# A change to a kernel

A Trainium2 kernel in raw Bass. Each change is traced through the code before it is run; then its result is given, and at the end why.

## The inputs

From the reference program:

~~~python
kernel_name = 'mk_vit_tower_cls_d1_tok_img1024_r4_4e689e'
~~~

The reference program's inputs, by name, type and shape:

~~~text
x: float32 [128, 3, 168, 168]
cls_tok: float32 [1, 1, 256]
L0_tok_pixel_masks: float32 [4, 1, 168, 168]
L0_tok_conv_w: float32 [256, 3, 14, 14]
L0_tok_class_emb: float32 [256]
L0_tok_la_ln_q_g: float32 [256]
L0_tok_la_ln_q_b: float32 [256]
L0_tok_la_wq: float32 [256, 256]
L0_tok_la_ln_kv_g: float32 [256]
L0_tok_la_ln_kv_b: float32 [256]
L0_tok_la_wkv: float32 [256, 512]
L0_tok_la_proj_w: float32 [256, 256]
L0_tok_la_proj_b: float32 [256]
L0_tok_ga_ln_q_g: float32 [256]
L0_tok_ga_ln_q_b: float32 [256]
L0_tok_ga_wq: float32 [256, 256]
L0_tok_ga_ln_kv_g: float32 [256]
L0_tok_ga_ln_kv_b: float32 [256]
L0_tok_ga_wkv: float32 [256, 512]
L0_tok_ga_proj_w: float32 [256, 256]
L0_tok_ga_proj_b: float32 [256]
L0_tok_mod_w: float32 [256, 256]
L0_tok_mod_b: float32 [256]
L0_ffn_w_router: float32 [256, 16]
L0_ffn_w_fc: float32 [16, 256, 128]
L0_ffn_w_gate: float32 [16, 256, 128]
L0_ffn_w_proj: float32 [16, 128, 256]
~~~

## The kernel

This version passes the check below. Parts that the changes do not touch are left out, as marked.

~~~python
from contextlib import ExitStack
import concourse.bass as bass
from concourse import mybir
F32 = mybir.dt.float32
I32 = mybir.dt.int32
F32R = mybir.dt.float32r
ALU = mybir.AluOpType
ACT = mybir.ActivationFunctionType
AX_X = mybir.AxisListType.X
P = 128
EPS = 1e-5
IMGS, CH, IMG, PS, CS = 128, 3, 168, 14, 3
C = 256
HEADS, DH = 8, 32
SIDE = IMG // PS // CS
WIN = SIDE * SIDE
KEYS = CS * CS
PIX = CH * PS * PS
KFULL = PIX // P
KREST = PIX - KFULL * P
KPAD = -(-KREST // 16) * 16
GI = 8
NG = IMGS // GI
GW = GI * WIN
GT = GW * KEYS
BLKS = ((0, 44 * KEYS), (44 * KEYS, 42 * KEYS), (86 * KEYS, 42 * KEYS))
NB = len(BLKS)
NPR = 3 * (KFULL + 1)
AHEAD, CONV_C, CONV_D = 8, 36, 21
TW = P // KEYS
TT = TW * KEYS
NTT = -(-GW // TW)
W0 = [min(TW * t, GW - TW) for t in range(NTT)]
TH = NTT * HEADS
QUADS = [range(i, min(i + 4, NTT)) for i in range(0, NTT, 4)]
SCALE = C ** -0.5
TOK = WIN + 2
TI = 7
R = TI * TOK
NT = -(-IMGS // TI)
LASTR = (IMGS - (NT - 1) * TI) * TOK
E, CAP, H = 16, 2, 128
TS = TI * CAP
SLOTS = NT * TS
ES = E * TS
EH = ES // 2
NEG = 1e30
COLS = ("la_ln_q_g", "la_ln_q_b", "la_ln_kv_g", "la_ln_kv_b", "la_proj_b",
        "ga_ln_q_g", "ga_ln_q_b", "ga_ln_kv_g", "ga_ln_kv_b", "class_emb")
def tower(nc, a, out):
    with ExitStack() as ctx:
        stack = ctx
        def sb(name, shape, dt=F32):
            return stack.enter_context(nc.sbuf_tensor(name, shape, dt))
        def sem(name):
            return ctx.enter_context(nc.semaphore(name))
        scratch = nc.dram_tensor("tower_rows", [IMGS * TOK, C], F32, kind="Internal").ap()
        scratch_img = scratch.rearrange("(b t) c -> b t c", t=TOK)
        ident = sb("ident", [P, P])
        mean_ones = sb("mean_ones", [P, P])
        own_window = sb("own_window", [P, TW])
        own_image = sb("own_image", [P, GI])
        own_seq = sb("own_seq", [P, TI])
        same_seq = sb("same_seq", [P, R])
        earlier = sb("earlier", [P, R])
# ... lines 66 to 69 left out
        router = sb("router", [P, 2, E])
        col_vectors = sb("col_vectors", [P, len(COLS), 2])
        cols = {n: col_vectors[:, i, :] for i, n in enumerate(COLS)}
        KEPT_ROWS = ("mod_b", "class_emb", "ga_proj_b")
        rows = {n: sb("row_" + n, [P, C]) for n in KEPT_ROWS}
# ... lines 75 to 99 left out
        v_bias = sb("v_bias", [P, 2])
        pe_t = sb("pe_t", [P, 2, 2, GT])
        red_sum = sb("red_sum", [P, 2, 2, P])
        red_hat = sb("red_hat", [P, C])
        red_hat_t = sb("red_hat_t", [P, 2, P])
        q_t = sb("q_t", [P, 2, P])
        stats = sb("stats", [P, NTT, 6])
        tok_var = sb("tok_var", [P, 3, NTT])
        rstd = sb("rstd", [P, NTT])
        st6 = sb("st6", [P, 2, 6])
        mv = sb("mv", [P, 2])
        score = sb("score", [P, NTT, HEADS])
        soft = sb("soft", [P, TW, KEYS])
        attn = sb("attn", [P, NTT, HEADS])
        lo_t = sb("lo_t", [P, 2, P])
        lo_part = sb("lo_part", [P, 2, P])
        with ExitStack() as stack:
            w_conv = sb("w_conv", [P, KFULL + 1, C])
            wkv = sb("wkv", [P, 2, 2 * C])
            gwkv = sb("gwkv", [P, 2, 2 * C])
            gwq = sb("gwq", [P, 2, C])
            gwk_fold = sb("gwk_fold", [P, 2, C])
            gq_block = sb("gq_block", [P, 2, HEADS])
            SETUP_ROWS = ("la_ln_kv_g", "ga_ln_kv_g")
            rows.update({n: sb("row_" + n, [P, C]) for n in SETUP_ROWS})
        stack = phase1
        tok = sb("tok", [P, NTT, C])
        qk = sb("qk", [P, 2, HEADS, P])
        ctxv = sb("ctxv", [P, 2, HEADS, P])
        masked = sb("masked", [P, 2, 4 * HEADS, TW])
        spread = sb("spread", [P, TH, TW])
        phase1.close()
        stack = ctx
        w_gate = sb("w_gate", [P, E, 2, H])
        w_fc = sb("w_fc", [P, E, 2, H])
        w_proj = sb("w_proj", [P, E, C])
        xb = sb("xb", [P, 2, NT, E, TS])
        h_rows = sb("h_rows", [P, NT, C])
        n_rows = sb("n_rows", [P, NT, C])
        logit = sb("logit", [P, NT, E])
        hot = sb("hot", [P, 2, NT, E])
        gt1 = sb("gt1", [P, NT, E])
        gt2 = sb("gt2", [P, NT, E])
        gt3 = sb("gt3", [P, NT, E])
        take = sb("take", [P, NT * E, CAP])
        give = sb("give", [P, NT * E, CAP])
        gate_col = sb("gate_col", [P, NT])
        stat6 = sb("stat6", [P, NT, 6])
        row_mv = sb("row_mv", [P, NT, 2])
        row_var = sb("row_var", [P, NT])
        row_rstd = sb("row_rstd", [P, NT])
        row_shift = sb("row_shift", [P, NT])
        s_slots = sb("s_slots", [P, 4, R])
        soft2 = sb("soft2", [P, 4, 3])
        nt_t = sb("nt_t", [P, 3, 2, R])
        h_t = sb("h_t", [P, 3, 2, R])
        disp = sb("disp", [P, 2, E, TI, CAP])
        comb = sb("comb", [P, 2, E, TI, CAP])
        comb_t = sb("comb_t", [P, 2, 2, R])
        o_rows = sb("o_rows", [P, 2, 2, C])
        hid = sb("hid", [P, 2, 2, SLOTS])
        y_rows = sb("y_rows", [P, 2, C])
        ps = ctx.enter_context(nc.psum_tensor("ps", [P, 8, 512], F32))
        masks_made = sem("masks_made")
        conv_w_in = sem("conv_w_in")
        weights_in = sem("weights_in")
        w_split = sem("w_split")
        raw_in = [sem(f"raw_in_{j}") for j in range(NB)]
        hi_made = sem("hi_made")
        lo_made = sem("lo_made")
        conv_done = sem("conv_done")
        conv_moved = sem("conv_moved")
        pe_front, pe_main, pe_tail = sem("pe_front"), sem("pe_main"), sem("pe_tail")
        act_front, act_main, act_tail = sem("act_front"), sem("act_main"), sem("act_tail")
# ... lines 174 to 177 left out
        group_kept = sem("group_kept")
        patch_out = sem("patch_out")
        cls_out = sem("cls_out")
        pre, pre_v = sem("pre"), sem("pre_v")
        cls_exp, cls_moved, cls_gathered = sem("cls_exp"), sem("cls_moved"), sem("cls_gathered")
        ffn_in, pad_zero = sem("ffn_in"), sem("pad_zero")
        h_in = [sem(f"h_in_{i}") for i in range(3)]
        rows_normal = [sem("even_rows_normal"), sem("odd_rows_normal")]
        h_turned, h_turned_moved = sem("h_turned"), sem("h_turned_moved")
# ... lines 187 to 190 left out
        logits_done = sem("logits_done")
        p2v = sem("p2v")
        gate_exp, ranked = sem("gate_exp"), sem("ranked")
        disp_made, disp_done, disp_moved = sem("disp_made"), sem("disp_done"), sem("disp_moved")
        up_done, silu_done, hid_done = sem("up_done"), sem("silu_done"), sem("hid_done")
        down_done, down_moved = sem("down_done"), sem("down_moved")
        comb_made, outs_turned, comb_moved = sem("comb_made"), sem("outs_turned"), sem("comb_moved")
        outs_moved, y_done, y_made = sem("outs_moved"), sem("y_done"), sem("y_made")
        out_sem = [sem("out_even"), sem("out_odd")]
        block = ctx.enter_context(nc.Block())
        def mpn(ap):
            return ap.rearrange("(m p) n -> p m n", p=P)
        LASTW = GW - W0[-2]
        CTX_FILLS = ((0, 0), (0, 1), (0, 2), (1, 0), (1, 1))
        NR = 11
        PF, PM, PT = 5, 5, 4
        AF, AM, AT = 5, 1, 4
        RED_HAT = 1 + 5 + NR + 1
        DF = RED_HAT + 2
        QUAD0 = 4 * 2 + 1
        SCORED = NTT + 2 * len(QUADS) + 5 + NR + 1
        SUBTRACTED = SCORED + 2
        SOFTMAXED = SUBTRACTED + 3
        SPREAD = SOFTMAXED + 2
        DM = SPREAD
        LOCAL, PATCHED = 1, 7
        DT = 8
        W_SPLIT = 4
        SQ_DONE = 4 + 2 * 5 + 2 + 3 + 3
        QHAT_DONE = SQ_DONE + 1 + NR + 3
        GQ_DONE = QHAT_DONE + HEADS
        SETUP_V = GQ_DONE + 2
        CLASS_V = SETUP_V + NR
        MASKS = 8 + 8 + 2 + E
        W_DMAS = 8 + len(KEPT_ROWS) + len(SETUP_ROWS) + 1
        LOTS = (range(0, 4), range(4, 11), range(11, NT))
        LATE = 4
        LOT_KNOWN = [sum(2 * len(lot) + 2 + NR for lot in LOTS[:i + 1]) for i in range(len(LOTS))]
        LOT_KNOWN[-1] += 2 * (LATE - 3)
        LN2_DONE = 2 * NT + len(LOTS) * (2 + NR) + 2 * NT + 2 + NR
        GATE_MAX = LN2_DONE + 3
        HOT_DONE = GATE_MAX + 3 + 5 + 1 + 5
        def lot_of(t):
            return next(i for i, lot in enumerate(LOTS) if t in lot)
        def normals(ln, t):
            return ln * len(range(t % 2, NT, 2)) + t // 2 + 1
        def cls_ctx_move(move, k, *args):
            move(ctxv[:, k // 2, :, 64 * (k % 2):64 * (k % 2) + 64].rearrange("p h (g b) -> p g h b", b=GI),
                 ps[:, 1 + k, :].rearrange("p (g h b) -> p g h b", g=NG // 2, h=HEADS), *args).then_inc(cls_moved, 1)
        cls_spread = spread[:, :, :].rearrange("p a w -> p (a w)")[:, 0:NG * HEADS * GI]\
            .rearrange("p (a b) -> p a b", b=GI)
        @block.sync
        def _(sp):
            def load(g, j):
                c, n = BLKS[j]
                if not isinstance(g, int) or g >= 1:
                    sp.wait_ge(lo_made, g * NB - NB + j + 1)
                src = a["x"][g] if isinstance(g, int) else a["x"][bass.ds(g, 1)].rearrange("o k t -> (o k) t")
                sp.dma_start(x_raw[:, 0:KFULL, c:c + n],
                             src[0:KFULL * P, c:c + n].rearrange("(k p) t -> p k t", p=P)).then_inc(raw_in[j], 16)
                sp.dma_start(x_raw[0:KPAD, KFULL, c:c + n], src[KFULL * P:KFULL * P + KPAD, c:c + n])\
                    .then_inc(raw_in[j], 16)
            def store(g):
                sp.wait_ge(dve_tail, g * DT + PATCHED)
                sp.dma_start(scratch_img[bass.ds(g * GI, GI), 1:1 + WIN, :], patch[:, :]).then_inc(patch_out, 16)
            for j in range(NB):
                load(0, j)
            sp.dma_start(scratch_img[:, 0:1, :], a["cls_tok"].broadcast_to([IMGS, 1, C])).then_inc(patch_out, 16)
            for g in (1, 2, 3):
                for j in range(NB):
                    load(g, j)
            with sp.Fori(1, NG - 3) as g:
                store(g - 1)
                for j in range(NB):
                    load(g + 3, j)
            for g in range(NG - 3, NG + 1):
                store(g - 1)
                if g == NG - 1:
                    sp.wait_ge(conv_done, NG * 2 * NB)
                    sp.dma_start(w_gate[:, :, :, :], a["w_gate"].rearrange("e (m p) h -> p e m h", p=P))\
                        .then_inc(ffn_in, 16)
                    sp.dma_start(w_fc[:, :, :, :], a["w_fc"].rearrange("e (m p) h -> p e m h", p=P))\
                        .then_inc(ffn_in, 16)
                    sp.dma_start(w_proj[:, :, :], a["w_proj"].rearrange("e h c -> h e c")).then_inc(ffn_in, 16)
            sp.wait_ge(pre_v, CLASS_V + 9)
            sp.wait_ge(patch_out, 16 + 16 * NG)
            sp.dma_start(scratch_img[:, 1 + WIN, :], patch[:, :]).then_inc(cls_out, 16)
            sp.wait_ge(cls_out, 16)
            sp.wait_ge(pad_zero, 1)
            for i, lot in enumerate(LOTS):
                for t in lot:
                    n = R if t < NT - 1 else LASTR
                    sp.dma_start(h_rows[0:n, t, :], scratch[t * R:t * R + n, :]).then_inc(h_in[i], 16)
            for t in range(NT):
                sp.wait_ge(y_made, t + 1)
                n = R if t < NT - 1 else LASTR
                sp.dma_start(out[t * R:t * R + n, :], y_rows[0:n, t % 2, :]).then_inc(out_sem[t % 2], 16)
            sp.wait_ge(out_sem[0], 16 * ((NT + 1) // 2))
            sp.wait_ge(out_sem[1], 16 * (NT // 2))
        @block.gpsimd
        def _(pool):
            pool.memset(ident[:, :], 0.0).then_inc(masks_made, 1)
            pool.memset(mean_ones[:, :], 1.0 / C).then_inc(masks_made, 1)
            for m in (own_window, own_image, own_seq, same_seq):
                pool.memset(m[:, :], 1.0).then_inc(masks_made, 1)
            pool.memset(gq_block[:, :, :], 0.0).then_inc(masks_made, 1)
            n = 7
            pool.wait_ge(masks_made, n)
            pool.affine_select(out=ident[:, :], in_=ident[:, :], compare_op=ALU.not_equal, fill=1.0, base=0,
                               pattern=[[-1, P]], channel_multiplier=1).then_inc(masks_made, 1)
            n += 1
            for m, size, pat in ((own_window, KEYS, [[-KEYS, TW]]), (own_image, WIN, [[-WIN, GI]]),
                                 (own_seq, TOK, [[-TOK, TI]]), (same_seq, TOK, [[-TOK, TI], [0, TOK]])):
                up = [[-s, k] for s, k in pat]
                pool.affine_select(out=m[:, :], in_=m[:, :], compare_op=ALU.is_ge, fill=0.0, base=0,
                                   pattern=pat, channel_multiplier=1).then_inc(masks_made, 1)
                n += 1
                pool.wait_ge(masks_made, n)
                pool.affine_select(out=m[:, :], in_=m[:, :], compare_op=ALU.is_ge, fill=0.0, base=size - 1,
                                   pattern=up, channel_multiplier=-1).then_inc(masks_made, 1)
                n += 1
                pool.wait_ge(masks_made, n)
            pool.affine_select(out=earlier[:, :], in_=same_seq[:, :], compare_op=ALU.is_ge, fill=0.0, base=-1,
                               pattern=[[1, R]], channel_multiplier=-1).then_inc(masks_made, 1)
            pool.tensor_scalar(neg_mask[:, :], same_seq[:, :], -1.0, NEG, ALU.add, ALU.mult).then_inc(masks_made, 1)
            for e in range(E):
                pool.memset(rank_w[:, e:e + 1], float(E - e)).then_inc(masks_made, 1)
            n += 2 + E
            assert n == MASKS
            def split_lo(g, j):
                c, n = BLKS[j]
                pool.wait_ge(hi_made, g * NB + j + 1)
                pool.tensor_tensor(x_lo[:, 0:KFULL, c:c + n], x_raw[:, 0:KFULL, c:c + n],
                                   x_hi[:, 0:KFULL, c:c + n].bitcast(F32), ALU.subtract)
                pool.tensor_tensor(x_lo[0:KREST, KFULL, c:c + n], x_raw[0:KREST, KFULL, c:c + n],
                                   x_hi[0:KREST, KFULL, c:c + n].bitcast(F32), ALU.subtract).then_inc(lo_made, 1)
            for j in range(NB):
                split_lo(0, j)
            with pool.Fori(1, NG) as g:
                for j in range(NB):
                    split_lo(g, j)
            pool.wait_ge(pre_v, CLASS_V + 9)
            pool.memset(h_rows[:, NT - 1, :], 0.0).then_inc(pad_zero, 1)
            for t in range(0, NT, 2):
                pool.wait_ge(p2v, LOT_KNOWN[lot_of(t)])
                pool.tensor_scalar(n_rows[0:R, t, :], h_rows[0:R, t, :], row_mv[0:R, t, 0:1], row_rstd[0:R, t:t + 1],
                                   ALU.subtract, ALU.mult).then_inc(rows_normal[0], 1)
            pool.wait_ge(p2v, LN2_DONE)
            for t in range(0, NT, 2):
                pool.tensor_scalar(n_rows[0:R, t, :], h_rows[0:R, t, :], row_mv[0:R, t, 0:1], row_rstd[0:R, t:t + 1],
                                   ALU.subtract, ALU.mult).then_inc(rows_normal[0], 1)
        @block.scalar
        def _(act):
            act.dma_start(w_conv[:, 0:KFULL, :], a["conv_w"][0:KFULL * P, :].rearrange("(k p) c -> p k c", p=P))\
                .then_inc(conv_w_in, 16)
            act.dma_start(w_conv[0:KPAD, KFULL, :], a["conv_w"][KFULL * P:KFULL * P + KPAD, :])\
                .then_inc(conv_w_in, 16)
            def split_hi(g, j):
                c, n = BLKS[j]
                act.wait_ge(raw_in[j], g * 32 + 32)
                if not isinstance(g, int) or g >= 1:
                    act.wait_ge(conv_done, g * 2 * NB - 2 * NB + 2 * j + 2)
                act.activation(x_hi[:, 0:KFULL, c:c + n], x_raw[:, 0:KFULL, c:c + n], ACT.Copy)
                act.activation(x_hi[0:KREST, KFULL, c:c + n], x_raw[0:KREST, KFULL, c:c + n], ACT.Copy)\
                    .then_inc(hi_made, 1)
            def conv_move(g, slot, n):
                c, w = BLKS[n // 2]
                act.wait_ge(conv_done, g * 2 * NB + n + 1)
                act.activation(pe_t[:, slot, n % 2, c:c + w], ps[:, n % 2, 0:w], ACT.Copy).then_inc(conv_moved, 1)
            def front(g):
                act.wait_ge(pe_front, g * PF + 2)
                for m in range(2):
                    act.activation(red_hat_t[:, m, :], ps[:, 3, P * m:P * m + P], ACT.Identity,
                                   bias=cols["la_ln_q_b"][:, m:m + 1], scale=cols["la_ln_q_g"][:, m:m + 1])\
                        .then_inc(act_front, 1)
                act.wait_ge(pe_front, g * PF + 3)
                act.activation(q_t[:, :, :], ps[:, 2, 0:C], ACT.Copy).then_inc(act_front, 1)
            def front_keys(g):
                for i, j in enumerate((0, 2)):
                    act.wait_ge(pe_front, g * PF + 4 + i)
                    act.activation(qk[:, :, j:HEADS:4, :],
                                   ps[:, 2 + j, :].rearrange("p (m h w) -> p m h w", m=2, h=2), ACT.Copy)\
                        .then_inc(act_front, 1)
            def tail_a(g):
                act.wait_ge(pe_tail, g * PT + 2)
                for m in range(2):
                    act.activation(lo_part[:, m, :], ps[:, 7, P * m:P * m + P], ACT.Identity,
                                   bias=cols["la_proj_b"][:, m:m + 1]).then_inc(act_tail, 1)
            def tail_b(g):
                act.wait_ge(pe_tail, g * PT + 3)
                act.activation(lo_all[:, bass.ds(g, 1), :], ps[:, 6, C:2 * C], ACT.Copy).then_inc(group_kept, 1)
            def body(g, slot, tail=True, nxt=True, split=True):
# ... lines 383 to 398 left out
                if nxt:
# ... lines 400 to 403 left out
                    conv_move(g + 1, 1 - slot, 5)
                for k, (m, q) in enumerate(CTX_FILLS):
                    act.wait_ge(ctx_done, g * len(CTX_FILLS) + k + 1)
                    n = len(QUADS[q]) * HEADS * TW
                    if q < 2:
                        act.activation(ctxv[:, m, :, W0[4 * q]:W0[4 * q] + 4 * TW].rearrange("p h (t w) -> p t h w", w=TW),
                                       ps[:, 4 + k % 2, 0:n].rearrange("p (t h w) -> p t h w", t=4, h=HEADS), ACT.Copy)\
                            .then_inc(ctx_moved, 1)
                    else:
                        act.activation(ctxv[:, :, :, W0[-2]:GW],
                                       ps[:, 4 + k % 2, 0:2 * HEADS * LASTW].rearrange("p (m h w) -> p m h w", m=2, h=HEADS),
# ... lines 415 to 426 left out
            for t, n in ((wkv, "la_wkv"), (wq, "la_wq"), (gwkv, "ga_wkv"), (gwq, "ga_wq"), (proj, "la_proj_w"),
                         (gproj, "ga_proj_w"), (mod_w[:, :, 0:C], "mod_w"), (router, "w_router")):
                act.dma_start(t if n == "mod_w" else t[:, :, :], mpn(a[n])).then_inc(weights_in, 16)
            for n in KEPT_ROWS + SETUP_ROWS:
                act.dma_start(rows[n][:, :], a[n].rearrange("(o c) -> o c", o=1).broadcast_to([P, C]))\
                    .then_inc(weights_in, 16)
            act.dma_start(col_vectors[:, :, :], a["cols"]).then_inc(weights_in, 16)
            for j in range(1, NB):
                split_hi(0, j)
            for j in range(NB):
                conv_move(0, 0, 2 * j)
                conv_move(0, 0, 2 * j + 1)
# ... lines 439 to 449 left out
            tail_b(NG - 1)
            act.wait_ge(pre_v, CLASS_V + 3)
            act.activation(s_mat[:, 0:P], s_mat[:, 0:P], ACT.Exp).then_inc(cls_exp, 1)
            for k in (0, 2):
# ... lines 454 to 459 left out
            def rows_move(t):
                act.wait_ge(rows_turned, t + 1)
                act.activation(nt_t[:, t % 3, :, :], ps[:, t % 2, 0:2 * R], ACT.Copy).then_inc(rows_moved, 1)
            def normal(t):
                act.activation(n_rows[0:R, t, :], h_rows[0:R, t, :], ACT.Identity, bias=row_shift[0:R, t:t + 1],
                               scale=row_rstd[0:R, t:t + 1]).then_inc(rows_normal[1], 1)
            for t in (1, 3):
                act.wait_ge(p2v, LOT_KNOWN[lot_of(t)])
                normal(t)
            for t in range(3):
                rows_move(t)
            for i in range(NT + 5):
                if i % 2 == 0 and i + 5 < NT:
                    act.wait_ge(p2v, LOT_KNOWN[lot_of(i + 5)])
                    normal(i + 5)
                if i + 3 < NT:
# ... lines 476 to 498 left out
            def silu(e):
                act.wait_ge(up_done, e + 1)
                if e >= 2:
                    act.wait_ge(hid_done, e - 1)
                act.activation(hid[:, e % 2, 0, :], ps[:, 2 * (e % 2), 0:SLOTS], ACT.Silu).then_inc(silu_done, 1)
# ... lines 504 to 518 left out
        def _(pe):
            def conv_part(g, first, count):
                for u in range(first, first + count):
# ... lines 522 to 524 left out
                    if u % (2 * NPR) == 0:
                        pe.wait_ge(lo_made, g * NB + j + 1)
                    if i == 0 and (n >= 2 or not isinstance(g, int) or g >= 1):
                        pe.wait_ge(conv_moved, g * 2 * NB + n - 1)
                    kk = P if k < KFULL else KREST
                    wt, xt = ((w_hi, x_hi), (w_hi, x_lo), (w_lo, x_hi))[part]
                    mm = pe.matmul(ps[:, m, 0:w], wt[0:kk, k, P * m:P * m + P], xt[0:kk, k, c:c + w],
                                   start=(i == 0), stop=(i == NPR - 1))
                    if i == NPR - 1:
                        mm.then_inc(conv_done, 1)
            def turn_window_sums(g, slot):
                pe.wait_ge(red_made, g * 2 * NB + 2 * NB)
                if not isinstance(g, int) or g >= 1:
                    pe.wait_ge(tok_moved, g * (NTT // 2))
                for m in range(2):
                    last = pe.transpose(ps[:, 2, P * m:P * m + P], red_sum[:, slot, m, :], ident[:, :])
                last.then_inc(pe_front, 1)
            def turn_red_hat(g):
                pe.wait_ge(dve_front, g * DF + RED_HAT)
                for m in range(2):
                    last = pe.transpose(ps[:, 3, P * m:P * m + P], red_hat[:, P * m:P * m + P], ident[:, :])
                last.then_inc(pe_front, 1)
            def queries(g):
                pe.wait_ge(act_front, g * AF + 2)
                for hc in range(2):
                    for m in range(2):
                        last = pe.matmul(ps[:, 2, P * hc:P * hc + P], wq[:, m, P * hc:P * hc + P], red_hat_t[:, m, :],
                                         start=(m == 0), stop=(m == 1))
                last.then_inc(pe_front, 1)
            def query_keys(g):
                pe.wait_ge(act_front, g * AF + 3)
                pe.wait_ge(conv_moved, g * 2 * NB + 2 * NB)
                for pair in ((0, 1), (2, 3)):
                    for m in range(2):
                        for hc in range(2):
                            for j in pair:
                                o = P * (2 * m + hc)
                                last = pe.matmul(ps[:, 2 + j, o:o + P], wk_fold[32 * j:32 * j + 32, hc, P * m:P * m + P],
                                                 q_t[32 * j:32 * j + 32, hc, :], start=True, stop=True)
                    last.then_inc(pe_front, 1)
            def gather_values(g, hc):
                if hc == 0:
                    pe.wait_ge(ctx_moved, g * len(CTX_FILLS) + len(CTX_FILLS))
                    if not isinstance(g, int) or g >= 1:
                        pe.wait_ge(group_kept, g)
# ... lines 570 to 577 left out
            def project(g):
                pe.wait_ge(act_tail, g * AT + 2)
                for m in range(2):
                    for hc in range(2):
                        last = pe.matmul(ps[:, 7, P * m:P * m + P], proj[:, hc, P * m:P * m + P], agg_t[:, hc, :],
                                         start=(hc == 0), stop=(hc == 1))
                last.then_inc(pe_tail, 1)
            def local_out(g):
                pe.wait_ge(dve_tail, g * DT + LOCAL)
                for m in range(2):
                    last = pe.transpose(ps[:, 6, C + P * m:C + P * m + P], lo_t[:, m, :], ident[:, :])
                last.then_inc(pe_tail, 1)
                for m in range(2):
                    last = pe.matmul(ps[:, 7, 0:C + HEADS], lo_t[:, m, :], mod_w[:, m, :], start=(m == 0), stop=(m == 1))
                last.then_inc(pe_tail, 1)
            def body(g, slot, tail=True, nxt=True, ahead=True):
                at = AHEAD
                def conv(n):
                    nonlocal at
                    if nxt:
                        conv_part(g + 1, at, n)
                        at += n
# ... lines 600 to 635 left out
                def weigh(dst, m, t, windows):
                    return pe.matmul(dst, tok[0:TT, t, P * m:P * m + P],
                                     spread[0:TT, HEADS * t:HEADS * t + HEADS, 0:windows], start=True, stop=True)
                for k, (m, q) in enumerate(CTX_FILLS):
                    if k >= 2:
                        pe.wait_ge(ctx_moved, g * len(CTX_FILLS) + k - 1)
                    bank = ps[:, 4 + k % 2, :]
                    if q < 2:
# ... lines 644 to 676 left out
            for b, w in enumerate((wkv, gwkv)):
# ... lines 678 to 681 left out
                last.then_inc(pre, 1)
            pe.wait_ge(pre_v, 4)
            for b, w in enumerate((wv_fold, gwv_fold)):
                for m in range(2):
# ... lines 686 to 699 left out
            conv_part(0, 30, 35)
            pe.wait_ge(pre_v, SQ_DONE)
            for m in range(2):
                last = pe.matmul(ps[:, 5, 1:2], mean_ones[:, :], small[:, 4 + m:5 + m], start=(m == 0), stop=(m == 1))
            last.then_inc(pre, 1)
            conv_part(0, 65, 15)
            pe.wait_ge(pre_v, QHAT_DONE)
            for hc in range(2):
                for m in range(2):
# ... lines 709 to 711 left out
            conv_part(0, 80, 10)
            pe.wait_ge(pre_v, GQ_DONE)
            for m in range(2):
                for hc in range(2):
                    last = pe.matmul(ps[:, 5, 8 + 8 * m:16 + 8 * m], gwk_fold[:, hc, P * m:P * m + P],
                                     gq_block[:, hc, :], start=(hc == 0), stop=(hc == 1))
            last.then_inc(pre, 1)
            pe.wait_ge(pre_v, SETUP_V)
            turn_window_sums(0, 0)
            turn_red_hat(0)
# ... lines 722 to 732 left out
            local_out(NG - 1)
            pe.wait_ge(pre_v, CLASS_V + 1)
            pe.transpose(ps[:, 0, 0:P], gs_all[:, :, :], ident[:, :]).then_inc(pre, 1)
            pe.wait_ge(pre_v, CLASS_V + 6)
            pe.transpose(ps[:, 0, P:2 * P], s_mat[:, 0:P], ident[:, :]).then_inc(pre, 1)
            pe.wait_ge(pre_v, CLASS_V + 8)
            pe.wait_ge(group_kept, NG)
            for k in range(4):
# ... lines 741 to 760 left out
            def turn_rows(t):
                pe.wait_ge(rows_normal[t % 2], normals(0, t))
                if t >= 2:
                    pe.wait_ge(rows_moved, t - 1)
                for m in range(2):
                    last = pe.transpose(ps[:, t % 2, R * m:R * m + R], n_rows[0:R, t, P * m:P * m + P],
                                        ident[0:R, 0:R])
                last.then_inc(rows_turned, 1)
            def products(t):
                pe.wait_ge(rows_moved, t + 1)
                if t >= 2:
                    pe.wait_ge(sums_masked, t - 1)
                for m in range(2):
                    last = pe.matmul(ps[0:R, 2 + t % 2, 0:R], nt_t[:, t % 3, m, :], nt_t[:, t % 3, m, :],
                                     start=(m == 0), stop=(m == 1))
                last.then_inc(sums_done, 1)
            def mix(t):
                pe.wait_ge(weighted, t + 1)
                if t >= 2:
                    pe.wait_ge(added, t - 1)
                pe.matmul(ps[0:R, 4 + t % 2, 0:C], s_slots[0:R, t % 4, :], n_rows[0:R, t, :],
                          start=True, stop=True).then_inc(mixed, 1)
            def turn_h(t):
                pe.wait_ge(added, t + 1)
                if t >= 1:
                    pe.wait_ge(h_turned_moved, t)
                for m in range(2):
                    last = pe.transpose(ps[:, 6, R * m:R * m + R], h_rows[0:R, t, P * m:P * m + P], ident[0:R, 0:R])
                last.then_inc(h_turned, 1)
            def route(t):
                pe.wait_ge(h_turned_moved, t + 1)
                for m in range(2):
                    last = pe.matmul(ps[0:R, 7, E * t:E * t + E], h_t[:, t % 3, m, :], router[:, m, :],
                                     start=(m == 0), stop=(m == 1))
                last.then_inc(logits_done, 1)
# ... lines 796 to 821 left out
            def up(e):
                if e == 0:
                    pe.wait_ge(ffn_in, 48)
                    pe.wait_ge(disp_moved, 2 * NT)
                if e >= 2:
                    pe.wait_ge(hid_done, e - 1)
                for i, w in enumerate((w_gate, w_fc)):
                    for m in range(2):
                        last = pe.matmul(ps[:, 2 * (e % 2) + i, 0:SLOTS], w[:, e, m, :], xb[:, m, :, e, :],
                                         start=(m == 0), stop=(m == 1))
                last.then_inc(up_done, 1)
# ... lines 833 to 872 left out
        def _(dve):
# ... lines 874 to 887 left out
            def first(ins):
                nonlocal made
                made += 1
                ins.then_inc(pre_v, 1)
            def first_settled():
                dve.wait_ge(pre_v, made)
            def window_sums(g, slot, n):
                c, w = BLKS[n // 2]
                dve.wait_ge(conv_moved, g * 2 * NB + n + 1)
                dve.tensor_reduce(red_sum[:, slot, n % 2, c // KEYS:(c + w) // KEYS],
                                  pe_t[:, slot, n % 2, c:c + w].rearrange("p (w k) -> p w k", k=KEYS), AX_X, ALU.add)\
                    .then_inc(red_made, 1)
# ... lines 900 to 911 left out
            for b, (f, gn) in enumerate(((wk_fold, "la_ln_kv_g"), (gwk_fold, "ga_ln_kv_g"))):
                dve.wait_ge(pre, b + 1)
                first(dve.tensor_tensor(f[:, :, :], ps[:, 6 + b, :].rearrange("p (h c) -> p h c", h=2),
                                        rows[gn][:, :].unsqueeze(1).broadcast_to([P, 2, C]), ALU.mult))
                dve.wait_ge(pre_v, made)
                first(dve.tensor_reduce(small[:, 0:2], f[:, :, :], AX_X, ALU.add))
                dve.wait_ge(pre_v, made)
                first(dve.tensor_scalar(small[:, 2:4], small[:, 0:2], -1.0 / C, None, ALU.mult))
                dve.wait_ge(pre_v, made)
                for hc in range(2):
                    first(dve.tensor_scalar(f[:, hc, :], f[:, hc, :], small[:, 2 + hc:3 + hc], SCALE,
# ... lines 923 to 932 left out
            dve.wait_ge(pre, 6)
            dve.wait_ge(pre_v, made)
            first(dve.tensor_copy(small[:, 0:1], ps[:, 5, 0:1]))
            dve.wait_ge(pre_v, made)
            first(dve.tensor_scalar(small[:, 2:4], cols["class_emb"][:, :], small[:, 0:1], None, ALU.subtract))
            dve.wait_ge(pre_v, made)
            first(dve.tensor_tensor(small[:, 4:6], small[:, 2:4], small[:, 2:4], ALU.mult))
            assert made == SQ_DONE
            dve.wait_ge(pre, 7)
            first(dve.tensor_scalar(small[:, 12:13], ps[:, 5, 1:2], EPS, None, ALU.add))
            dve.wait_ge(pre_v, made)
            rsqrt(first, first_settled, small[:, 12:13], small[:, 6:7], 1)
            dve.wait_ge(pre_v, made)
            first(dve.tensor_scalar(small[:, 8:10], small[:, 2:4], small[:, 6:7], None, ALU.mult))
            dve.wait_ge(pre_v, made)
            first(dve.tensor_tensor(small[:, 10:12], small[:, 8:10], cols["ga_ln_q_g"][:, :], ALU.mult))
            dve.wait_ge(pre_v, made)
            first(dve.tensor_tensor(small[:, 8:10], small[:, 10:12], cols["ga_ln_q_b"][:, :], ALU.add))
            assert made == QHAT_DONE
# ... lines 952 to 960 left out
            first(dve.tensor_copy(mod_w[:, :, C:C + HEADS], ps[:, 5, 8:24].rearrange("p (m h) -> p m h", m=2)))
            dve.wait_ge(pre_v, made)
            first(dve.tensor_tensor(rows["class_emb"][:, :], rows["class_emb"][:, :], rows["ga_proj_b"][:, :], ALU.add))
            assert made == SETUP_V, made
            def variance(step, settled, st, eps, dst, v):
                step(dve.tensor_scalar(v[:, 1:2], st[:, 1:2], st[:, 4:5], None, ALU.subtract))
                step(dve.tensor_scalar(v[:, 2:3], st[:, 2:3], st[:, 5:6], 4.0 / C, ALU.add, ALU.mult))
                settled()
                step(dve.scalar_tensor_tensor(out=v[:, 3:4], in0=v[:, 1:2], scalar=v[:, 1:2], in1=v[:, 2:3],
                                              op0=ALU.mult, op1=ALU.add))
                settled()
                step(dve.tensor_scalar(dst, v[:, 3:4], 0.25, eps, ALU.mult, ALU.add))
            def front(g, between=None):
                n = 0
                def step(ins):
                    nonlocal n
                    n += 1
                    ins.then_inc(dve_front, 1)
                def settled():
                    dve.wait_ge(dve_front, g * DF + n)
# ... lines 981 to 998 left out
            def tail_step(ins):
                nonlocal tail_n
                tail_n += 1
                ins.then_inc(dve_tail, 1)
            def tail_local(g, slot):
                nonlocal tail_n
                tail_n = 0
                dve.wait_ge(act_tail, g * AT + 4)
                tail_step(dve.scalar_tensor_tensor(out=lo_t[:, :, :], in0=red_sum[:, slot, :, :], scalar=1.0 / KEYS,
                                                   in1=lo_part[:, :, :], op0=ALU.mult, op1=ALU.add))
            def tail_stats(g):
                dve.wait_ge(group_kept, g + 1)
                tail_step(dve.bn_stats(st6[:, 1, :], lo_all[:, bass.ds(g, 1), :]))
                settled = lambda: dve.wait_ge(dve_tail, g * DT + tail_n)
                settled()
                variance(tail_step, settled, st6[:, 1, :], EPS, lo_var[:, bass.ds(g, 1)], var[:, 8:16])
                dve.wait_ge(pe_tail, g * PT + 4)
                dve.wait_ge(patch_out, g * 16 + 16)
                tail_step(dve.tensor_tensor(patch[:, :], ps[:, 7, 0:C], rows["mod_b"][:, :], ALU.add))
                assert tail_n == PATCHED
                tail_step(dve.tensor_copy(gs_all[:, bass.ds(g, 1), :], ps[:, 7, C:C + HEADS]))
                assert tail_n == DT
            def body(g, slot, tail=True, nxt=True):
                n = 0
                def step(ins):
                    nonlocal n
                    n += 1
                    ins.then_inc(dve_main, 1)
                def settled():
                    dve.wait_ge(dve_main, g * DM + n)
                def sums(i):
                    if nxt:
                        window_sums(g + 1, 1 - slot, i)
                made_at = {}
                def mask(q):
                    dve.wait_ge(pe_main, g * PM + 1 + q)
                    a = HEADS * len(QUADS[q])
                    step(dve.tensor_tensor(masked[0:TT, q % 2, 0:a, :],
                                           ps[0:TT, 4 + q % 2, 0:a * TW].rearrange("p (a w) -> p a w", w=TW),
                                           own_window[0:TT, :].unsqueeze(1).broadcast_to([TT, a, TW]), ALU.mult))
                    made_at[q] = n
                def reduce(q):
                    dve.wait_ge(dve_main, g * DM + made_at[q])
                    a = HEADS * len(QUADS[q])
                    step(dve.tensor_reduce(score[0:TT, 4 * q:4 * q + len(QUADS[q]), :], masked[0:TT, q % 2, 0:a, :],
                                           AX_X, ALU.add))
                for t in range(NTT):
                    if t % 2 == 0:
                        dve.wait_ge(tok_moved, g * (NTT // 2) + t // 2 + 1)
                    step(dve.bn_stats(stats[0:TT, t, :], tok[0:TT, t, :]))
                    if tail and t == 1:
                        tail_local(g - 1, 1 - slot)
                    if t == 3:
# ... lines 1052 to 1073 left out
                settled()
                by_rstd = rstd[0:TT, :].unsqueeze(2).broadcast_to([TT, NTT, HEADS])
                step(dve.tensor_tensor(score[0:TT, :, :], score[0:TT, :, :], by_rstd, ALU.mult))
                assert n == SCORED, (n, SCORED)
# ... lines 1078 to 1081 left out
                top, total = soft_max[0:TH, :], soft_sum[0:TH, :]
                per_window = top.unsqueeze(2).broadcast_to([TH, TW, KEYS])
                step(dve.tensor_reduce(top, sp_, AX_X, ALU.max))
                settled()
# ... lines 1086 to 1100 left out
                step(dve.tensor_tensor(spread[0:TT, :, :],
                                       attn[0:TT, :, :].rearrange("p t h -> p (t h)").unsqueeze(2)
                                       .broadcast_to([TT, TH, TW]),
                                       own_window[0:TT, :].unsqueeze(1).broadcast_to([TT, TH, TW]), ALU.mult))
                assert n == DM, n
                sums(4)
                sums(5)
                last_stats = (lambda: tail_stats(g - 1)) if tail else None
                if nxt:
                    front(g + 1, last_stats)
                elif tail:
                    last_stats()
            for i in range(4, 2 * NB):
                window_sums(0, 0, i)
            front(0)
# ... lines 1116 to 1122 left out
            dve.wait_ge(dve_tail, NG * DT)
            top = soft_max[:, 0:GI]
            rsqrt(first, first_settled, lo_var[:, :], lo_rstd[:, :], NG)
            dve.wait_ge(pre_v, made)
            by_lo = lo_rstd[:, :].unsqueeze(2).broadcast_to([P, NG, HEADS])
            first(dve.tensor_tensor(gs_all[:, :, :], gs_all[:, :, :], by_lo, ALU.mult))
            dve.wait_ge(pre, 10)
            gsp = ps[:, 0, 0:P].rearrange("p (b w) -> p b w", w=WIN)
            first(dve.tensor_reduce(top, gsp, AX_X, ALU.max))
            dve.wait_ge(pre_v, made)
            gsm = s_mat[:, 0:P].rearrange("p (b w) -> p b w", w=WIN)
            first(dve.tensor_tensor(gsm, gsp, top.unsqueeze(2).broadcast_to([P, GI, WIN]), ALU.subtract))
            dve.wait_ge(cls_exp, 1)
            first(dve.tensor_reduce(soft_sum[:, 0:GI], gsm, AX_X, ALU.add))
            dve.wait_ge(pre_v, made)
            first(dve.reciprocal(top, soft_sum[:, 0:GI]))
            dve.wait_ge(pre_v, made)
            first(dve.tensor_tensor(gsm, gsm, top.unsqueeze(2).broadcast_to([P, GI, WIN]), ALU.mult))
            dve.wait_ge(pre, 11)
            first(dve.tensor_tensor(gs_all[:, :, :], ps[:, 0, P:2 * P].rearrange("p (g h) -> p g h", g=NG), by_lo,
                                    ALU.mult))
            dve.wait_ge(pre_v, made)
            first(dve.tensor_tensor(cls_spread, gs_all[:, :, :].rearrange("p g h -> p (g h)").unsqueeze(2)
                                    .broadcast_to([P, NG * HEADS, GI]),
                                    own_image[:, :].unsqueeze(1).broadcast_to([P, NG * HEADS, GI]), ALU.mult))
            assert made == CLASS_V + 8
            for k in (1, 3):
                dve.wait_ge(pre, 12 + k)
                cls_ctx_move(dve.tensor_copy, k)
            dve.wait_ge(pre, 17)
            dve.wait_ge(patch_out, 16 + 16 * NG)
            first(dve.tensor_tensor(patch[:, :], ps[:, 6, 0:C], rows["class_emb"][:, :], ALU.add))
            n2 = 0
            def step(ins):
                nonlocal n2
                n2 += 1
                ins.then_inc(p2v, 1)
            def settled():
                dve.wait_ge(p2v, n2)
            def row_stats(t):
                step(dve.bn_stats(stat6[0:R, t, :], h_rows[0:R, t, :]))
                dve.wait_ge(p2v, n2)
                step(dve.bn_aggr(row_mv[0:R, t, :], stat6[0:R, t, :]))
            def find_rstd(tiles):
                lo, hi = tiles[0], tiles[-1] + 1
                settled()
                step(dve.tensor_scalar(row_var[0:R, lo:hi], row_mv[0:R, lo:hi, 1], EPS, None, ALU.add))
                settled()
                rsqrt(step, settled, row_var[0:R, lo:hi], row_rstd[0:R, lo:hi], hi - lo)
                settled()
                step(dve.scalar_tensor_tensor(out=row_shift[0:R, lo:hi], in0=row_mv[0:R, lo:hi, 0], scalar=-1.0,
                                              in1=row_rstd[0:R, lo:hi], op0=ALU.mult, op1=ALU.mult))
            def lot_stats(i):
                dve.wait_ge(h_in[i], 16 * len(LOTS[i]))
                for t in LOTS[i]:
                    step(dve.bn_stats(stat6[0:R, t, :], h_rows[0:R, t, :]))
                settled()
                for t in LOTS[i]:
                    step(dve.bn_aggr(row_mv[0:R, t, :], stat6[0:R, t, :]))
                find_rstd(LOTS[i])
                assert n2 == LOT_KNOWN[i]
            dve.wait_ge(pad_zero, 1)
            lot_stats(0)
            lot_stats(1)
            for i in range(NT + 3):
                if i == LATE:
                    lot_stats(2)
                if i < NT:
                    dve.wait_ge(sums_done, i + 1)
                    if i >= 4:
                        dve.wait_ge(mixed, i - 3)
                    dve.tensor_tensor(s_slots[0:R, i % 4, :], ps[0:R, 2 + i % 2, 0:R], neg_mask[0:R, :], ALU.add)\
                        .then_inc(sums_masked, 1)
                if 1 <= i <= NT:
                    t = i - 1
                    dve.wait_ge(exped, t + 1)
                    dve.reciprocal(soft2[0:R, t % 4, 2:3], soft2[0:R, t % 4, 1:2]).then_inc(inverted, 1)
                if i < NT:
                    dve.wait_ge(sums_masked, i + 1)
                    dve.tensor_reduce(soft2[0:R, i % 4, 0:1], s_slots[0:R, i % 4, :], AX_X, ALU.max, negate=True)\
                        .then_inc(max_found, 1)
                if i >= 3:
                    t = i - 3
                    dve.wait_ge(mixed, t + 1)
                    dve.tensor_tensor(h_rows[0:R, t, :], h_rows[0:R, t, :], ps[0:R, 4 + t % 2, 0:C], ALU.add)\
                        .then_inc(added, 1)
                    dve.wait_ge(added, t + 1)
                    row_stats(t)
            find_rstd(range(NT))
            assert n2 == LN2_DONE, n2
            lg = logit[0:R, :, :]
            def wide(col):
                return col.unsqueeze(2).broadcast_to([R, NT, E])
            dve.wait_ge(logits_done, NT)
            settled()
# ... lines 1218 to 1230 left out
            settled()
            rw = rank_w[0:R, :].unsqueeze(1).broadcast_to([R, NT, E])
            for k in range(2):
                left = lg if k == 0 else gt1[0:R, :, :]
                step(dve.tensor_reduce(gate_col[0:R, :], left, AX_X, ALU.max))
                settled()
# ... lines 1237 to 1254 left out
            for s in range(2):
# ... lines 1256 to 1261 left out
                settled()
            by_seq = own_seq[0:R, :].unsqueeze(1).unsqueeze(3).broadcast_to([R, E, TI, CAP])
            def per_slot(dst, src, t, made_sem):
                dve.tensor_tensor(dst[0:R, t % 2, :, :, :],
                                  src[0:R, E * t:E * t + E, :].unsqueeze(2).broadcast_to([R, E, TI, CAP]),
                                  by_seq, ALU.mult).then_inc(made_sem, 1)
            for t in range(NT):
# ... lines 1269 to 1285 left out
            def comb_move(t):
                b = t % 2
                dve.wait_ge(outs_turned, t + 1)
                if t >= 2:
                    dve.wait_ge(y_done, t - 1)
                dve.tensor_copy(comb_t[0:EH, b, :, :],
                                ps[0:EH, 2 + b, 0:C].rearrange("p (k r) -> p k r", k=2)[:, :, 0:R])\
                    .then_inc(comb_moved, 1)
# ... lines 1294 to 1296 left out
            for t in range(NT):
# ... lines 1298 to 1304 left out
                if t >= 2:
                    dve.wait_ge(out_sem[b], 16 * (t // 2))
                dve.tensor_tensor(y_rows[0:R, b, :], ps[0:R, 4 + b, 0:C], h_rows[0:R, t, :], ALU.add)\
                    .then_inc(y_made, 1)
def kernel(**inputs):
# ... lines 1310 to 1313 left out
    pad = KFULL * P + KPAD - PIX
    x = v["x"].reshape(NG, GI, CH, SIDE, CS, PS, SIDE, CS, PS).transpose(0, 2, 5, 8, 1, 3, 6, 4, 7)
    x = _np.concatenate([x.reshape(NG, PIX, GT), _np.zeros((NG, pad, GT), _np.float32)], axis=1)
    conv_w = v["L0_tok_conv_w"].reshape(C, PIX).T
    conv_w = _np.concatenate([conv_w, _np.zeros((pad, C), _np.float32)], axis=0)
    arrays = {"x": x, "conv_w": _np.ascontiguousarray(conv_w), "cls_tok": v["cls_tok"]}
    for n in ("class_emb", "la_ln_q_g", "la_ln_q_b", "la_wq", "la_ln_kv_g", "la_ln_kv_b", "la_wkv", "la_proj_w",
              "la_proj_b", "ga_ln_q_g", "ga_ln_q_b", "ga_wq", "ga_ln_kv_g", "ga_ln_kv_b", "ga_wkv", "ga_proj_w",
              "ga_proj_b", "mod_w", "mod_b"):
        arrays[n] = v["L0_tok_" + n]
    for n in ("w_router", "w_fc", "w_gate", "w_proj"):
        arrays[n] = v["L0_ffn_" + n]
    arrays["cols"] = _np.stack([v["L0_tok_" + n].reshape(2, P) for n in COLS]).transpose(2, 0, 1)
    arrays = {n: _np.ascontiguousarray(x) for n, x in arrays.items()}
    nc = _bacc.Bacc("TRN2", target_bir_lowering=False, num_devices=1)
    aps = {n: nc.dram_tensor("in_" + n, x.shape, F32, kind="ExternalInput").ap() for n, x in arrays.items()}
    out = nc.dram_tensor("out_rows", (IMGS * TOK, C), F32, kind="ExternalOutput").ap()
    tower(nc, aps, out)
    r = _run(nc, [{"in_" + n: x for n, x in arrays.items()}], core_ids=[0])
    return r.results[0]["out_rows"].reshape(IMGS, TOK, C)
~~~

## The check

Each version is built for the chip and then run in the instruction-level simulator with its race detector on. The run must end, and the outputs must be finite and agree with the reference within bounds. A version can fail by a data race, a semaphore race, a deadlock, NaN or inf, wrong values, a read of memory that it has not written, or a refusal by the build. The simulator fills memory that was never written with NaN and refuses most reads of bytes that still belong to an earlier tile.

## Change 1, to the kernel above

~~~diff
--- before.py
+++ after.py
@@ -133,8 +133,8 @@
         w_gate = sb("w_gate", [P, E, 2, H])
         w_fc = sb("w_fc", [P, E, 2, H])
         w_proj = sb("w_proj", [P, E, C])
+        h_rows = sb("h_rows", [P, NT, C])
         xb = sb("xb", [P, 2, NT, E, TS])
-        h_rows = sb("h_rows", [P, NT, C])
         n_rows = sb("n_rows", [P, NT, C])
         logit = sb("logit", [P, NT, E])
         hot = sb("hot", [P, 2, NT, E])
@@ -224,6 +224,7 @@
         MASKS = 8 + 8 + 2 + E
         W_DMAS = 8 + len(KEPT_ROWS) + len(SETUP_ROWS) + 1
         LOTS = (range(0, 4), range(4, 11), range(11, NT))
+        EARLY_TILES = (NG - 1) * GI // TI
         LATE = 4
         LOT_KNOWN = [sum(2 * len(lot) + 2 + NR for lot in LOTS[:i + 1]) for i in range(len(LOTS))]
         LOT_KNOWN[-1] += 2 * (LATE - 3)
@@ -253,9 +254,13 @@
             def store(g):
                 sp.wait_ge(dve_tail, g * DT + PATCHED)
                 sp.dma_start(scratch_img[bass.ds(g * GI, GI), 1:1 + WIN, :], patch[:, :]).then_inc(patch_out, 16)
+            def rows_back(t):
+                n = R if t < NT - 1 else LASTR
+                sp.dma_start(h_rows[0:n, t, :], scratch[t * R:t * R + n, :]).then_inc(h_in[lot_of(t)], 16)
             for j in range(NB):
                 load(0, j)
-            sp.dma_start(scratch_img[:, 0:1, :], a["cls_tok"].broadcast_to([IMGS, 1, C])).then_inc(patch_out, 16)
+            sp.dma_start(scratch_img[:, 0:TOK:TOK - 1, :], a["cls_tok"].broadcast_to([IMGS, 2, C]))\
+                .then_inc(patch_out, 16)
             for g in (1, 2, 3):
                 for j in range(NB):
                     load(g, j)
@@ -267,20 +272,30 @@
                 store(g - 1)
                 if g == NG - 1:
                     sp.wait_ge(conv_done, NG * 2 * NB)
-                    sp.dma_start(w_gate[:, :, :, :], a["w_gate"].rearrange("e (m p) h -> p e m h", p=P))\
-                        .then_inc(ffn_in, 16)
-                    sp.dma_start(w_fc[:, :, :, :], a["w_fc"].rearrange("e (m p) h -> p e m h", p=P))\
-                        .then_inc(ffn_in, 16)
-                    sp.dma_start(w_proj[:, :, :], a["w_proj"].rearrange("e h c -> h e c")).then_inc(ffn_in, 16)
+                    sp.wait_ge(patch_out, 16 * NG)
+                    for t in range(EARLY_TILES):
+                        rows_back(t)
+            sp.wait_ge(patch_out, 16 + 16 * NG)
+            sp.wait_ge(pad_zero, 1)
+            for t in range(EARLY_TILES, NT):
+                rows_back(t)
+            for i, lot in enumerate(LOTS):
+                sp.wait_ge(h_in[i], 16 * len(lot))
             sp.wait_ge(pre_v, CLASS_V + 9)
-            sp.wait_ge(patch_out, 16 + 16 * NG)
             sp.dma_start(scratch_img[:, 1 + WIN, :], patch[:, :]).then_inc(cls_out, 16)
             sp.wait_ge(cls_out, 16)
-            sp.wait_ge(pad_zero, 1)
             for i, lot in enumerate(LOTS):
-                for t in lot:
-                    n = R if t < NT - 1 else LASTR
-                    sp.dma_start(h_rows[0:n, t, :], scratch[t * R:t * R + n, :]).then_inc(h_in[i], 16)
+                full = [t for t in lot if t < NT - 1 or LASTR == R]
+                n = len(full) * TI
+                sp.dma_start(h_rows[TOK - 1:R:TOK, full[0]:full[-1] + 1, :],
+                             scratch_img[full[0] * TI:full[0] * TI + n, TOK - 1, :].rearrange("(t b) c -> b t c", b=TI))\
+                    .then_inc(h_in[i], 16)
+                if len(full) < len(lot):
+                    sp.dma_start(h_rows[TOK - 1:LASTR:TOK, NT - 1, :], scratch_img[(NT - 1) * TI:IMGS, TOK - 1, :])\
+                        .then_inc(h_in[i], 16)
+            sp.dma_start(w_gate[:, :, :, :], a["w_gate"].rearrange("e (m p) h -> p e m h", p=P)).then_inc(ffn_in, 16)
+            sp.dma_start(w_fc[:, :, :, :], a["w_fc"].rearrange("e (m p) h -> p e m h", p=P)).then_inc(ffn_in, 16)
+            sp.dma_start(w_proj[:, :, :], a["w_proj"].rearrange("e h c -> h e c")).then_inc(ffn_in, 16)
             for t in range(NT):
                 sp.wait_ge(y_made, t + 1)
                 n = R if t < NT - 1 else LASTR
@@ -329,7 +344,7 @@
             with pool.Fori(1, NG) as g:
                 for j in range(NB):
                     split_lo(g, j)
-            pool.wait_ge(pre_v, CLASS_V + 9)
+            pool.wait_ge(conv_done, NG * 2 * NB)
             pool.memset(h_rows[:, NT - 1, :], 0.0).then_inc(pad_zero, 1)
             for t in range(0, NT, 2):
                 pool.wait_ge(p2v, LOT_KNOWN[lot_of(t)])
@@ -1173,7 +1188,7 @@
                 step(dve.scalar_tensor_tensor(out=row_shift[0:R, lo:hi], in0=row_mv[0:R, lo:hi, 0], scalar=-1.0,
                                               in1=row_rstd[0:R, lo:hi], op0=ALU.mult, op1=ALU.mult))
             def lot_stats(i):
-                dve.wait_ge(h_in[i], 16 * len(LOTS[i]))
+                dve.wait_ge(h_in[i], 16 * (len(LOTS[i]) + 1 + (NT - 1 in LOTS[i] and LASTR < R)))
                 for t in LOTS[i]:
                     step(dve.bn_stats(stat6[0:R, t, :], h_rows[0:R, t, :]))
                 settled()
~~~

### Trace

1. The hunks in order.
- `h_rows` is allocated before `xb`, so both move inside the late SBUF region; `n_rows` and everything after it stay put.
- `EARLY_TILES = (NG - 1) * GI // TI` is new.
- `rows_back(t)` is new: `scratch` to `h_rows`, semaphore `h_in[lot_of(t)]`.
- The `cls_tok` DMA writes token rows 0 and 17 of every image, on `patch_out`.
- The FFN weight loads leave the `g == NG - 1` branch. A wait on `patch_out` and tiles 0 to `EARLY_TILES - 1` take their place.
- After the loop come the remaining tiles, waits on `h_in`, the class row store, strided class row loads and then the FFN weights.
- Pool zeroes the last tile after `conv_done`, no longer after `pre_v`.
- `lot_stats` waits for a larger `h_in`.

2. Constants. SIDE=4, WIN=16, KEYS=9, TOK=18, R=126, NG=16, NT=19, LASTR=2*18=36, GT=1152. EARLY_TILES=120//7=17. Tiles 0 to 16 hold images 0 to 118, and stores 0 to 14 fill images 0 to 119. No early tile reaches image 120.

3. Placement, per partition. `w_gate`, `w_fc` and `w_proj` take 16384 bytes each, 49152 together. `h_rows` takes 19*256*4=19456 and `xb` 2*19*16*14*4=34048. From the start of the late region, `h_rows` now spans 49152 to 68608, where it used to span 83200 to 102656. `xb` spans 68608 to 102656, and `n_rows` starts at 102656 as before. The total is unchanged.

4. Which phase 1 bytes lie under the early `h_rows`? The allocations of `x_raw`, `x_hi`, `x_lo`, `w_hi` and `w_lo` are among the lines left out. By their use the three x buffers take 5*1152*4=23040 bytes each, 69120 in all. The passing code could load the first 49152 bytes right after `sp.wait_ge(conv_done, NG * 2 * NB)`, which fits x buffers at the base. `h_rows` would then end 512 bytes inside them. The exact order cannot be settled from the printed lines, and no printed line contradicts it.

5. Given that placement, is every x access over? conv_done=96 counts the last matmul of each of 16*6 outputs. PE waited for `lo_made` on each block, Pool for `hi_made`, and ScalarE for `raw_in`. The loads, both splits and the matmul reads therefore precede the 96. The new DMAs stand after that wait on SP, and the new Pool memset has its own `pool.wait_ge(conv_done, NG * 2 * NB)`.

6. Are the early scratch rows complete when read? At g=15 SP has issued the cls DMA and stores 0 to 14, giving 16+15*16=256. The wait is `16 * NG`=256, the sum of everything issued, so no later increment can fill it in place of an earlier one. Store 15 is issued afterwards and writes images 120 to 127, disjoint from the early tile reads. The Trainium skill says a full completion count means that all data has landed, and queue order alone does not; here the full count is used.

7. Does row 17 hold written data when `rows_back` copies whole tiles? `scratch_img[:, 0:TOK:TOK - 1, :]` selects indices 0 and 17, shape [128, 2, 256]. The source previously broadcast to [128, 1, 256]; a middle size of 1 also broadcasts to 2 if the input has that leading form, which the earlier call points to. Row 17 then holds finite cls_tok values. They are placeholders to be replaced.

8. Do the counts of `patch_out` still agree with DVE? The cls transfer is still one DMA with +16. In `tail_stats`, g=0 waits 16, g=7 waits 128, g=15 waits 256: each is cls plus g earlier stores, and store g cannot exist until DVE has written `patch`. The final waits are 16+256=272, the full sum.

9. Last tiles. SP waits for 272 and then `pad_zero`. Tile 17 reads images 119 to 125, and tile 18 writes 36 partitions from images 126 and 127. The memset of tile 18 on all partitions comes before its DMA. Tiles 0 to 16 occupy other columns, so their transfers may be in flight beside the memset.

10. Could the class row store overwrite scratch while a tile is still reading it? The three waits are 64, 112 and 128 for 4, 7 and 8 tiles, each the sum issued so far on its semaphore. They precede the store of row 17. `cls_out`=16 is awaited before any reload of that row. This closes both the DRAM hazard and the write-after-write in `h_rows`.

11. Strided class loads. `h_rows[17:126:18, ...]` names partitions 17, 35, 53, 71, 89, 107, 125: seven.
- Lot 0: tiles 0 to 3, images 0 to 27, source [28, C] rearranged to [7, 4, C].
- Lot 1: tiles 4 to 10, images 28 to 76, [7, 7, C].
- Lot 2: full tiles 11 to 17, images 77 to 125, [7, 7, C]. Then `17:36:18` gives partitions 17 and 35 of tile 18 from images 126 and 127.

Image 7t+b lands on tile t, partition 18b+17, which is its token 17. The values are placed correctly.

12. Is a partition step of 18 legal? The one-row rule for dim 0 in the Trainium skill's SBUF page concerns compute engines. For DMAs, its DMA page rules out partition steps in later dims; here the partition is dim 0, the later dims step inside the partition, and the last one is 256 contiguous floats. No DMA touches PSUM.

13. `h_in` totals: lot 0 reaches 16*5=80, lot 1 16*8=128, lot 2 16*10=160. The DVE formula gives 4+1+0, 7+1+0, 8+1+1, the same totals. DVE therefore reads no placeholder row and no tile in transit.

14. Which guard did Pool lose with `pre_v`? Its next writes go to `n_rows`, over phase 1 bytes. They wait for `p2v` at LOT_KNOWN, which needs DVE's `h_in` wait, which needs SP's reloads, which need `pre_v` CLASS_V+9. The old order still holds transitively. `row_mv` and `row_rstd` are DVE results behind the same count.

15. Is there a cycle now that SP stops in more places? SP waits at `patch_out`, `pad_zero` (Pool, behind conv_done only), `h_in` (its own DMAs) and `pre_v`. DVE reaches CLASS_V+9 through `pre` 17 and `patch_out` 272, both available without `ffn_in` or any `h_in`. `pe.wait_ge(ffn_in, 48)` stands in `up`, after dispatch, and SP issues the three loads before its first `y_made` wait. No circular wait appears.

16. Moved neighbours. The weights now arrive after all phase 1 reads; x bytes under them are idle as in step 5. `xb` covers other phase 1 bytes, but is filled by dispatch, long after the class pass. PE's first read of the weights follows 48, the sum of three DMAs.

17. Weighing. The riskiest access is the early write of `h_rows` in tiles 0 to 16 during group 15, since its bytes are shown idle in this trace only if they fall within convolution buffers. `sp.wait_ge(conv_done, NG * 2 * NB)` closes it, with 68608 under 69120; the unseen allocation order is the residual doubt. Every count, index and reload order agrees, so the forecast is a pass.

Verdict before the run: it passes the check (chance of passing: 84 in 100).

### Result

The version passed the check.

## Why change 1 passed

A near version failed with a data race:

~~~text
RaceCondition: Single-core race (core 0)
WRITE(tower_rows) without proper synchronization with prior op READ(tower_rows) that updates h_in_0 to 16, but this WRITE only waited on h_in_0 >= 0. Both are SDMA packets (numbered per (queue, engine) ring, over the whole run, in the order their producers registered them): prior is packets on HWDGE queue of SP (qSPDynamicHW) engines 0,1,2,3,4,5,6,7,8,9,10,11,12,13 (#112 on engine 0); current is packets on HWDGE queue of SP (qSPDynamicHW) engines 0,1,2,3,4,5,6,7,8,9,10,11,12,13,14,15 (#132 on engine 0): the two DMAs spray these bytes over their engines differently (or the simulator does not kn [cut]
[cut]
~~~

From that version to this one:

~~~diff
--- before.py
+++ after.py
@@ -280,9 +280,10 @@
             for t in range(EARLY_TILES, NT):
                 rows_back(t)
+            for i, lot in enumerate(LOTS):
+                sp.wait_ge(h_in[i], 16 * len(lot))
             sp.wait_ge(pre_v, CLASS_V + 9)
             sp.dma_start(scratch_img[:, 1 + WIN, :], patch[:, :]).then_inc(cls_out, 16)
             sp.wait_ge(cls_out, 16)
             for i, lot in enumerate(LOTS):
-                sp.wait_ge(h_in[i], 16 * len(lot))
                 full = [t for t in lot if t < NT - 1 or LASTR == R]
                 n = len(full) * TI
~~~

The easiest break was the DRAM rows in `scratch`. `rows_back` now reads whole tiles, including a placeholder in token row 17, before the class rows exist. Then `sp.dma_start(scratch_img[:, 1 + WIN, :], patch[:, :])` overwrites that row in every image. A tile load still in flight would share those bytes with the store.

What keeps it right is `sp.wait_ge(h_in[i], 16 * len(lot))`, placed before the store. It demands 64, 112 and 128, exactly the sums issued so far on the three semaphores.

The near version had the same wait after the store, inside the reload loop. Its message names this hazard: a WRITE of `tower_rows` against a prior READ that updates `h_in_0` to 16, while the write "only waited on h_in_0 >= 0". The tile numbers are not named; 14 engines against 16 likely fits a 126-partition tile load and the store over 128 images.

The message gives as its ground that the two DMAs spray these bytes over their engines differently, or that the simulator cannot tell (its text is cut there). The DMA page of the Trainium skill agrees: nothing orders DMAs across the 16 engines, even when one queue issues them, and only a full completion count shows that one has finished. The wait on `pre_v` follows stores into `scratch`, never these loads. Whether the near version goes wrong on a chip was not run.

The trace in hindsight. The forecast was right. Step 10 decided it: the waits of 64, 112 and 128 precede the row 17 store, which is the order whose absence the near version's message reports. Steps 4, 5 and 17 rest on a guess about left-out allocations, with `h_rows` ending at 68608 under an assumed 69120. The pass supports that the early writes are safe in this layout, but it does not show the allocation order. Step 7 inferred the shape of `cls_tok` from the earlier call, and the accepted build settles that. Step 15 relies partly on left-out PE and ScalarE lines, and the completed run settles the absence of a deadlock.

To carry over. When DRAM rows are read back early and part of them is rewritten later, check that the rewriting DMA is issued only after every earlier read is known complete, as by a wait for its full completion count, even on the same queue if the two DMAs spray these bytes over their engines differently.
